# A change to a kernel

A Trainium2 kernel in raw Bass. Each change is traced through the code before it is run; then its result is given, and at the end why.

## The inputs

The reference program's inputs, by name, type and shape:

~~~text
x: float32 [6250, 128]
src: int32 [106250]
dst: int32 [106250]
edge_attr_20: float32 [106250, 20]
edge_weight: float32 [106250]
L0_gnn_W: float32 [128, 128]
L0_gnn_b: float32 [128]
L0_gnn_gamma: float32 [128]
L0_gnn_beta: float32 [128]
L1_gnn_W_in2f: float32 [128, 128]
L1_gnn_W_f1: float32 [128, 20]
L1_gnn_b_f1: float32 [128]
L1_gnn_W_f2: float32 [128, 128]
L1_gnn_b_f2: float32 [128]
L1_gnn_W_o1: float32 [128, 128]
L1_gnn_b_o1: float32 [128]
L1_gnn_W_o2: float32 [128, 128]
L1_gnn_b_o2: float32 [128]
L2_gnn_theta_w: float32 [4, 128, 128]
L2_gnn_theta_b: float32 [4, 128]
L2_gnn_phi_w: float32 [4, 128, 128]
L2_gnn_phi_b: float32 [4, 128]
L3_gnn_W1: float32 [128, 128]
L3_gnn_b1: float32 [128]
L3_gnn_W2: float32 [128, 128]
L3_gnn_b2: float32 [128]
~~~

## The kernel

This version passes the check below. Parts that the changes do not touch are left out, as marked.

~~~python
import concourse.bass as bass
from concourse import mybir
from contextlib import ExitStack
P = 128
N = 6250
E = 106250
F = 128
K_ATTR = 20
NT = -(-N // P)
N_PAD = NT * P
GROUP = 7
SIZES = [6] * 7 + [5, 2]
STARTS = [sum(SIZES[:g]) for g in range(len(SIZES))]
NG = len(SIZES)
GN = GROUP * P
UNROLL = 32
HALF = 16
T = -(-E // (P * UNROLL)) * UNROLL
ITERS = T // UNROLL
E_PAD = P * T
FULL = E // T
REST = E - FULL * T
SLOTS = 32
BUFS = 4
# ... lines 25 to 32 left out
BIG = 1.0e38
EPS = 1e-5
ALPHA = 0.01
# ... lines 36 to 55 left out
def pieces(n, per):
    return [(t, min(per, n - t)) for t in range(0, n, per)]
def gnn_kernel(nc, x, src, dst, edge_attr, edge_weight, w0, b0, gamma, beta, w_in2f, w_f1, b_f1,
               w_f2, b_f2, w_o1, b_o1, w_o2, b_o2, theta_w, theta_b, phi_w, phi_b, w1, b1, w2, b2, out):
    f32, i32, u32, bf16 = mybir.dt.float32, mybir.dt.int32, mybir.dt.uint32, mybir.dt.bfloat16
# ... lines 61 to 65 left out
    with ctx:
        def sb(name, shape, dt=f32):
            return ctx.enter_context(nc.sbuf_tensor(name, shape, dt))
        def dram(name, shape, dt=f32):
            return nc.dram_tensor(name, shape, dt, kind="Internal").ap()
        cleared = []
        def sem(name, phase=True):
            s = ctx.enter_context(nc.semaphore(name))
            if phase:
                cleared.append(s)
            return s
        def wait(eng, s, value):
            if not isinstance(value, int) or value > 0:
                eng.wait_ge(s, value)
        def hold(eng, s, value):
            if not isinstance(value, int) or value > 0:
                eng.wait_ge(s, value)
                if not isinstance(value, int):
                    eng.sem_inc(held[eng.engine], 1)
        table = dram("table", (N_PAD, F))
        run_rows = dram("run_rows", (E_PAD + 2, F))
        fill_rows = dram("fill_rows", (E_PAD + N_PAD, F))
        attr_pad = dram("attr_pad", (E_PAD, K_ATTR))
# ... lines 89 to 94 stand in the diff
        fill_view = fill_rows[0:E_PAD, :].rearrange("(p t) f -> p (t f)", t=T)
        XF = sb("XF", [P, NT * F])
        TF = sb("TF", [P, NT * F])
        X = XF[:, :].rearrange("p (t f) -> p t f", t=NT)
        TBL = TF[:, :].rearrange("p (t f) -> p t f", t=NT)
        BASE = sb("BASE", [P, NT, F])
# ... lines 101 to 111 left out
        iota_p = sb("iota_p", [P, 1])
        iota_bf = sb("iota_bf", [P, P], bf16)
        iota_i = sb("iota_i", [P, P], i32)
        iota_pi = sb("iota_pi", [P, 1], i32)
        Z = sb("Z", [P, NT * F // 2])
        zeros = Z[:, 0:HALF * F]
        neutral = sb("neutral", [2, F])
# ... lines 119 to 124 stand in the diff
            v = WORK[:, k * (T + 8):k * (T + 8) + T + 1]
            return v if dt == f32 else v.bitcast(dt)
        SRC, DP, LOI, HII = (field(k, i32) for k in range(4))
        SRC_LO, SRC_HI, DSTF = (field(k) for k in range(4, 7))
# ... lines 129 to 133 left out
        idx_sum = sb("idx_sum", [P, NT], i32)
        idx_max = sb("idx_max", [P, NT], i32)
        idx_first = sb("idx_first", [P, NT], i32)
# ... lines 137 to 143 stand in the diff
        CHAIN = sb("CHAIN", [P, P])
        CONT_R = sb("CONT_R", [P, P])
        CHAIN_R = sb("CHAIN_R", [P, P])
        upper = CONT_R
# ... lines 148 to 154 stand in the diff
        raw = NR[:, :, :, :].rearrange("p a b f -> p (a b) f")
        stats = sb("stats", [P, 2 * NG, 6])
# ... lines 157 to 159 left out
        WT = sb("WT", [P, 2, F])
# ... lines 161 to 165 left out
        WE = sb("WE", [P, LAYERS, 2 * F])
# ... lines 167 to 195 left out
        def gsl(g, first=0, n=None):
            a = STARTS[g] + first
            return slice(a, a + (SIZES[g] if n is None else n))
        def group_rows(ap, g):
            return ap[gsl(g).start * P:gsl(g).stop * P, :].rearrange("(t p) f -> p t f", p=P)
        def bank(i, n=1):
            return banks[i // 2][:, i % 2 * 512:(i % 2 + n) * 512]
# ... lines 203 to 207 left out
        loads_s, loads_a, consts = sem("loads_s"), sem("loads_a"), sem("consts")
        order_v, order_p, order_a = sem("order_v"), sem("order_p"), sem("order_a")
        pe_done, cp_done = sem("pe_done"), sem("cp_done")
        blocks_ready, blocks_out = sem("blocks_ready"), sem("blocks_out")
        hot, counted = sem("hot"), sem("counted")
        blanked, picked = sem("blanked"), sem("picked")
        ht_scaled, ht_turned = sem("ht_scaled"), sem("ht_turned")
        src_turned, src_sb = sem("src_turned"), sem("src_sb")
        staged, reduced = sem("staged"), sem("reduced")
        stored = [sem(f"stored{i}") for i in range(BUFS)]
        zeroed = [sem(f"zeroed{i}") for i in range(2)]
        rows_in = [sem(f"rows_in{i}") for i in range(2)]
        fill_in = [sem(f"fill_in{i}") for i in range(2)]
        attr_in = [sem(f"attr_in{i}") for i in range(2)]
        acc_in = [sem(f"acc_in{i}") for i in range(2)]
        spread, compared = sem("spread"), sem("compared")
        attr_turned, attr_sb = sem("attr_turned"), sem("attr_sb")
        hidden, gelu_done, filtered = sem("hidden"), sem("gelu_done"), sem("filtered")
        expanded, messaged = sem("expanded"), sem("messaged")
        summed, totalled = sem("summed"), sem("totalled")
        held = {e.engine: sem(f"held_{n}") for n, e in (("sp", nc.sync), ("pool", nc.gpsimd))}
        based, bn_ready, bn_root, bn_done = sem("based"), sem("bn_ready"), sem("bn_root"), sem("bn_done")
        rows_used, var_ready, std_ready = sem("rows_used"), sem("var_ready"), sem("std_ready")
        norm_ready, feat_ready = sem("norm_ready"), sem("feat_ready")
        turned, turned_sb = sem("turned"), sem("turned_sb")
        projected, table_ready, evicted = sem("projected"), sem("table_ready"), sem("evicted")
        table_out = sem("table_out")
        agg_turned, agg_sb, agg_projected = sem("agg_turned"), sem("agg_sb"), sem("agg_projected")
        split, rest, split_mid, split_low = sem("split"), sem("rest"), sem("split_mid"), sem("split_low")
        keys_in = [sem(f"keys_in{i}") for i in range(2)]
# ... lines 238 to 248 stand in the diff
            gathers = [0] * SLOTS
            rows = [0, 0]
            patches = 0
        total = Total()
        def clear():
            with nc.Block() as block:
                @block.sync
                def _(sp):
                    sp.sem_clear(range(cleared[0].num, cleared[-1].num + 1))
        class Steps:
            def __init__(self, eng, s):
                self.eng, self.s, self.n = eng, s, 0
            def did(self, ins):
                self.n += 1
                return ins.then_inc(self.s, 1)
            def join(self):
                wait(self.eng, self.s, self.n)
            def then(self, ins):
                self.did(ins)
                self.join()
        with nc.Block() as block:
            @block.gpsimd
            def _(pool):
                pool.memset(SRC[:, 0:T], 0).then_inc(consts, 1)
# ... lines 273 to 278 stand in the diff
                st.did(pool.iota(iota_i[:], [[1, P]], base=0, channel_multiplier=0))
                st.join()
                pool.affine_select(out=ident[:], in_=ones[:], compare_op=ALU.is_equal, fill=0.0,
                                   base=0, pattern=[[-1, P]], channel_multiplier=1)
                pool.affine_select(out=lower[:], in_=ones[:], compare_op=ALU.is_ge, fill=0.0,
                                   base=0, pattern=[[-1, P]], channel_multiplier=1)
                pool.affine_select(out=upper[:], in_=ones[:], compare_op=ALU.is_ge, fill=0.0,
                                   base=0, pattern=[[1, P]], channel_multiplier=-1)
            @block.vector
            def _(dve):
                dve.memset(X[:, NT - 1, :], 0.0).then_inc(consts, 1)
                dve.memset(zeros[:], 0.0)
                dve.memset(neutral[:], -BIG)
                dve.memset(no_node[:], float(2 * N_PAD))
                dve.memset(ones_bf[:], 1.0)
# ... lines 294 to 299 stand in the diff
                def load(o, i, single=False):
# ... lines 301 to 312 stand in the diff
                sp.dma_start(X[0:N - (NT - 1) * P, NT - 1, :], x[(NT - 1) * P:N, :]).then_inc(x_in, 16)
                sp.wait_ge(loads_s, n)
            @block.scalar
            def _(act):
                n = 0
                def load(o, i, single=False):
                    nonlocal n
                    act.dma_start(o, i, allow_slow_non_contiguous=single).then_inc(loads_a, 16)
                    n += 16
# ... lines 322 to 336 left out
        with nc.Block() as block:
            @block.tensor
            def _(pe):
                for k in range(NW):
                    wait(pe, cp_done, k - 3)
# ... lines 342 to 351 left out
                pe.wait_ge(cp_done, NW)
# ... lines 353 to 360 left out
            def _(act):
                for k in range(NW):
                    act.wait_ge(pe_done, k + 1)
                    p = bank(k % 4)[:, 0:F]
                    if k < 2:
                        last = act.copy(WT[:, k, :], p)
                    elif k in (2, 4):
                        g, lin = (WF2G, WF2L) if k == 2 else (WO2G, WO2L)
                        act.activation(g[:], p, ACT.Copy, scale=SMU_G)
                        last = act.activation(lin[:], p, ACT.Copy, scale=ALPHA)
                    elif k == 3:
                        last = act.copy(WO1[:], p)
                    else:
                        which, l = divmod(k - 5, LAYERS)
                        last = act.copy(WE[:, l, 0:F] if which == 0 else BASE[:, l, :], p)
                    last.then_inc(cp_done, 1)
# ... lines 377 to 386 left out
            def _(pool):
                for j in range(QUAD):
                    pool.tensor_copy(WB[:, j, j * K_ATTR:(j + 1) * K_ATTR], wf1[:])
                    pool.tensor_copy(WB[:, j, KA - 1:KA], cols[:, 3:4])
                pool.memset(pick_one[:, KA - 1:KA], 1.0).then_inc(order_p, 1)
                pool.tensor_copy(first_dst[:], DP[:, 1:2])
                pool.affine_select(out=G[:, 0, :], in_=ones[:], compare_op=ALU.is_equal, fill=0.0,
# ... lines 394 to 399 stand in the diff
                st.did(dve.tensor_tensor(KEEP[:], DP[:, 0:T], DP[:, 1:T + 1], ALU.is_equal))
                st.did(dve.tensor_copy(iota_p[:], iota_pi[:]))
                st.did(dve.tensor_copy(iota_bf[:], iota_i[:]))
                st.did(dve.tensor_copy(SRCF[:], SRC[:, 0:T]))
                st.did(dve.tensor_copy(DSTF[:, 0:T], DP[:, 1:T + 1]))
# ... lines 405 to 410 left out
                st.did(dve.tensor_copy(seg[:, 3:4], DSTF[:, 0:1]))
                st.did(dve.tensor_copy(seg[:, 2:3], KEEP[:, 0:1]))
                st.join()
                st.did(dve.tensor_scalar(SCAT[:], DSTF[:, 0:T], seg[:, 3:4], 0.0, ALU.is_equal, ALU.add,
                                         accum_out=seg[:, 0:1]))
# ... lines 416 to 431 stand in the diff
        OL = WORK[:, 0:BLOCKS * P // 2].bitcast(bf16)
        ohl = OL.rearrange("p (t n) -> p t n", t=BLOCKS)
        OH = WORK[:, BLOCKS * P // 2:BLOCKS * (P + NT + 1) // 2].bitcast(bf16)
# ... lines 435 to 447 left out
        def table_row(ap, column):
            return bass.IndirectOffsetOnAxis(column.bitcast(u32), 0)
        def node_stats(dve, st, g):
# ... lines 451 to 454 left out
            wait(dve, feat_ready, g - 1)
# ... lines 456 to 458 left out
            dve.tensor_single_scalar(norm[:, s, 0, 0:n], mv[:, s, 0:n, 1], EPS, ALU.add).then_inc(var_ready, 1)
        def node_scale(dve, st, g):
# ... lines 461 to 463 left out
            dve.scalar_tensor_tensor(norm[:, s, 2, 0:n], mv[:, s, 0:n, 0], -1.0, norm[:, s, 1, 0:n],
                                     ALU.mult, ALU.mult).then_inc(norm_ready, 1)
        def node_norm(act, g):
# ... lines 467 to 470 left out
            wait(act, turned, g - 1)
# ... lines 472 to 493 left out
        with nc.Block() as block:
            @block.vector
            def _(dve):
                st = Steps(dve, order_v)
                le, tile, upto, last, first, has, root, node = (tmpn[:, k, :] for k in range(8))
# ... lines 499 to 508 left out
                dve.tensor_copy(deg[:], bank(0)[:, 0:NT]).then_inc(cp_done, 1)
# ... lines 510 to 534 left out
                dve.tensor_single_scalar(bnp[:, 2:3], bnp[:, 1:2], EPS, ALU.add).then_inc(bn_ready, 1)
# ... lines 536 to 539 left out
                dve.tensor_tensor(bnp[:, 6:7], cols[:, 2:3], bnp[:, 5:6], ALU.subtract).then_inc(bn_done, 1)
                for k, tiles in enumerate(splits):
                    dve.wait_ge(rows_landed[k], 16 * len(tiles))
# ... lines 543 to 546 left out
                dve.scalar_tensor_tensor(last_pad[:, 1:NT + 1], upto, float(BLOCK), le, ALU.mult, ALU.add)\
                    .then_inc(cp_done, 1)
                dve.wait_ge(pe_done, 2)
                st.then(dve.tensor_copy(first, bank(7)[:, 0:NT]))
                dve.tensor_tensor(deg[:], last_pad[:, 1:NT + 1], first, ALU.subtract).then_inc(cp_done, 1)
                dve.wait_ge(cp_done, 3)
                dve.tensor_single_scalar(has, deg[:], 1.0, ALU.min).then_inc(order_v, 1)
                st.n += 1
# ... lines 555 to 560 stand in the diff
                        i = dve.tensor_tensor(TBL[:, gsl(g, t, n), :],
                                              bank(2 + 2 * (g % 2) + t // 4)[:, 0:n * P]
                                              .rearrange("p (t f) -> p t f", f=F),
                                              dinv[:, gsl(g, t, n)].unsqueeze(2).to_broadcast([P, n, F]), ALU.mult)
# ... lines 565 to 584 left out
            def _(pe):
                def first_product(g):
                    pe.wait_ge(feat_ready, g + 1)
                    wait(pe, turned_sb, g)
                    turn_features(pe, g, 2).then_inc(turned, 1)
                    pe.wait_ge(turned_sb, g + 1)
                    wait(pe, evicted, g)
# ... lines 592 to 600 left out
                pe.wait_ge(cp_done, 1)
# ... lines 602 to 626 left out
            def _(act):
# ... lines 628 to 653 left out
                act.wait_ge(cp_done, 3)
                act.activation(tmpn[:, 6, :], deg[:], ACT.Sqrt, bias=ones[:, 0:1]).then_inc(order_a, 1)
            @block.gpsimd
            def _(pool):
                pool.iota(KEYS_I, [[P, NT], [0, SPREAD]], base=ONE, channel_multiplier=1)
                pool.wait_ge(blocks_ready, 1)
                pool.wait_ge(blocks_out, 32)
                for k, tiles in enumerate(splits):
                    for t in tiles:
                        pool.indirect_dma_start(BLK[:, t, :], None, dst_blocks,
                                                table_row(dst_blocks, idx_first[:, t:t + 1]))\
                            .then_inc(rows_landed[k], 16)
                    total.rows[k] += 16 * len(tiles)
            @block.sync
            def _(sp):
                n = 0
                def store(o, i):
                    nonlocal n
                    sp.dma_start(o, i).then_inc(loads_s, 16)
                    n += 16
                sp.dma_start(dst_blocks[0:P * BLOCKS, :].rearrange("(p t) e -> p (t e)", p=P),
                             DSTF[:, 0:T]).then_inc(blocks_out, 16)
# ... lines 676 to 685 left out
                for g in range(NG):
                    sp.dma_start(group_rows(x_rows, g), X[:, gsl(g), :]).then_inc(x_saved, 16)
                for k in range(ACCS):
# ... lines 689 to 694 stand in the diff
                store(rows[T // P * P:T, :], keyt[0:T % P, T // P, :])
                for k in range(2):
                    rows = src_rows[k, :].rearrange("(t p) -> t p", p=P)
                    full = T // P
                    store(rows[0:full * P, :].rearrange("(b t) p -> t b p", t=P), srct[:, k, 0:full, :])
                    store(rows[full * P:T, :], srct[0:T - full * P, k, full, :])
                store_table(sp)
                sp.wait_ge(loads_s, n)
# ... lines 703 to 710 stand in the diff
                if g == 0:
                    for h in range(2):
                        pool.wait_ge(zeroed[h], 16 * ITERS)
                pool.wait_ge(table_ready, g + 1)
                for t in range(SIZES[g]):
                    k = STARTS[g] + t
                    pool.indirect_dma_start(fill_rows, table_row(fill_rows, idx_first[:, k:k + 1]),
# ... lines 718 to 753 stand in the diff
                for g in range(NG + lag):
                    if g < NG:
                        front(g)
                    if g >= lag and on_v is not None:
                        dve.wait_ge(projected, g - lag + 1)
# ... lines 759 to 766 stand in the diff
                        on_a(act, g)
                if norm_x:
                    for g in range(NG + 2):
                        if 1 <= g <= NG:
                            copy_turned(act, g - 1, 0)
                        if g < NG:
                            node_norm(act, g)
                        if g >= 2:
                            rows(g - 2)
                else:
                    for g in range(NG):
                        copy_turned(act, g, 0)
# ... lines 779 to 786 stand in the diff
                    turn_features(pe, g, 0).then_inc(turned, 1)
                    pe.wait_ge(turned_sb, g + 1)
                    wait(pe, table_ready, g - 1 if len(weights) == 1 else g)
                    if on_v is not None and on_a is not None:
                        wait(pe, based, g)
                    for k, weight in enumerate(weights):
                        for t in range(SIZES[g]):
                            first = 2 + 2 * (k if len(weights) > 1 else g % 2)
                            m = nc.tensor.matmul(bank(first + t // 4)[:, t % 4 * F:(t % 4 + 1) * F],
                                                 FT[:, g % 2, t * P:(t + 1) * P], weight,
                                                 start=True, stop=True)
# ... lines 798 to 805 stand in the diff
                store_table(sp)
                sp.wait_ge(table_out, 16 * NG)
                if save:
                    sp.wait_ge(x_saved, 16 * NG)
        def turns(k):
            return T // COLS if k < OWN else 1
        def passing(maximum, times, pbase, fill=False, back=()):
            base = [total.gathers[k] + times * (16 * turns(k)) for k in range(SLOTS)]
# ... lines 814 to 819 stand in the diff
                return products(g, 2 * (g % 3))
            def pool_part(pool):
# ... lines 822 to 835 left out
                pool.addr_align(256, max_nops=8)
                with pool.Fori(1, ROUNDS) as it:
# ... lines 838 to 847 stand in the diff
                def indices(c, b):
                    wait(act, reduced, (c - BUFS + 1) * HALF)
                    act.copy(stage[:, b, :], SRCF[:, ds(c * HALF, HALF)]).then_inc(staged, 1)
                def rows_out(m, h):
                    act.wait_ge(oh_used, m * CHUNKS)
                    wait(act, e_turned, m - 1)
# ... lines 854 to 864 left out
                for g in range(NG + 1):
                    if g < NG:
                        wait(act, split_low, g - 2)
                        for t, n, ps in rest_banks(g):
                            act.copy(ps, TBL[:, gsl(g, t, n), :])
                        act.copy(PIECES[0][:, gsl(g), :], TBL[:, gsl(g), :]).then_inc(split, 1)
# ... lines 871 to 876 left out
                act.addr_align(256, max_nops=8)
                with act.Fori(1, ROUNDS - 1) as it:
# ... lines 879 to 884 stand in the diff
                st.did(dve.tensor_copy(bank(6)[:, 0:LOW * KW], KEYS[:, 0:LOW * KW]))
                st.did(dve.tensor_copy(bank(7)[:, 0:(CHUNKS - LOW) * KW], KEYS[:, LOW * KW:CHUNKS * KW]))
# ... lines 887 to 900 left out
                def one_hot(it, h, c):
# ... lines 902 to 904 left out
                    wait(dve, oh_used, n - 1)
                    shape = [P, PART, BATCH // SPREAD, SPREAD]
                    dve.tensor_tensor(OHOT[:, (h * CHUNKS + c) % 2, :, :].rearrange("p k (a e) -> p k a e", e=SPREAD),
# ... lines 908 to 910 left out
                                      ALU.is_equal).then_inc(onehot, 1)
                def body(it, first=False, last=False):
                    for j in range(SPAN):
# ... lines 914 to 921 left out
                        elif slot >= OWN:
                            dve.wait_ge(landed[slot], base[slot] + 16)
                        else:
                            dve.wait_ge(landed[slot], base[slot] + it * 32 + 16 * (h + 1))
                        wait(dve, reduced, t)
# ... lines 927 to 938 left out
                st.then(dve.tensor_tensor(carry_t[:, 0, 1:P], bank(0)[:, 0:P - 1],
                                          (CONT_R if maximum else CONT)[:, 1:P],
                                          ALU.add if maximum else ALU.mult))
# ... lines 942 to 953 stand in the diff
                def turn_rows(m, h):
                    pe.wait_ge(e_copied, m)
# ... lines 956 to 981 left out
                nc.tensor.transpose(bank(0)[:, 0:P], RUN[:, BUFS - 1, HALF - 1, :], ident[:]).then_inc(pe_done, 1)
                pe.wait_ge(cp_done, 1)
                nc.tensor.transpose(bank(1)[:, 0:P], carry_t[:, 1, :], ident[:]).then_inc(pe_done, 1)
                pe.wait_ge(cp_done, 2)
            def sp_part(sp):
                def store(c, b, first, n):
                    hold(sp, reduced, c * HALF + first + n)
                    sp.dma_start(run_view[:, ds((c * HALF + first) * F, n * F)],
                                 RUN[:, b, first:first + n, :].rearrange("p t f -> p (t f)")).then_inc(stored[b], 16)
                def load_keys(m, h):
                    hold(sp, onehot, (m - 2) * CHUNKS)
                    sp.dma_start(EKEYS_I[:, h, :], src_keys[ds((m * COLS + OWN) * P, BATCH)]
                                 .rearrange("(a n) -> a n", a=1).to_broadcast([P, BATCH])).then_inc(keys_in[h], 16)
                def restore():
                    sp.wait_ge(oh_used, LAST * CHUNKS)
                    for g in range(NG):
                        if "table" in back:
                            sp.dma_start(TBL[:, gsl(g), :], group_rows(table, g)).then_inc(tbl_back, 16)
                        if "x" in back:
                            sp.dma_start(X[:, gsl(g), :], group_rows(x_rows, g)).then_inc(x_back, 16)
                def body(it, last=False):
                    for b in range(BUFS):
# ... lines 1004 to 1011 stand in the diff
                                .then_inc(zeroed[b % 2], 16)
                        if last and b == BUFS - 1:
                            for first, n in tail:
                                store(c, b, first, n)
# ... lines 1016 to 1021 left out
                sp.addr_align(256, max_nops=8)
# ... lines 1023 to 1043 stand in the diff
            total.patches += runs * 32
            for s in range(2):
                total.rows[s] += runs * 16 * sum(SIZES[s::2])
        def post_gcn(bias):
            def post(dve, st, g, s):
                rows = NR[:, s, 0:SIZES[g], :]
                st.then(dve.tensor_tensor(rows, rows, TBL[:, gsl(g), :], ALU.add))
                st.then(dve.tensor_tensor(rows, rows, per_node(g), ALU.mult))
                if bias is None:
                    return dve.scalar_tensor_tensor(X[:, gsl(g), :], rows, 0.0, X[:, gsl(g), :],
                                                    ALU.max, ALU.add)
                return dve.tensor_tensor(FE[:, s, 0:SIZES[g], :], rows,
                                         bias_g[:, bias, :].unsqueeze(1).to_broadcast([P, SIZES[g], F]), ALU.add)
# ... lines 1057 to 1083 left out
        layer(False, idx_sum, post_gcn(None), True, [WT[:, 1, :]], (None, plain_rows), scatter=True,
              back=("table", "x"))
        QI = UNROLL // QUAD
        attr_view = attr_pad.rearrange("(p t) k -> p (t k)", t=T)
        with nc.Block() as block:
            @block.gpsimd
            def _(pool):
                pool.indirect_dma_start(HX[:, 2 * QUAD - 1, :], None, table,
                                        bass.IndirectOffsetOnAxis(first_dst[:].bitcast(u32), 0))\
                    .then_inc(patched, 16)
# ... lines 1094 to 1110 left out
            def _(sp):
# ... lines 1112 to 1132 left out
            def _(pe):
# ... lines 1134 to 1199 left out
            def _(act):
# ... lines 1201 to 1245 left out
            def _(dve):
# ... lines 1247 to 1298 left out
        def post_edgeconv(onto_x):
            def post(dve, st, g, s):
                rows = NR[:, s, 0:SIZES[g], :]
                st.then(dve.tensor_tensor(rows, rows, BASE[:, gsl(g), :], ALU.add))
                if onto_x:
                    return dve.scalar_tensor_tensor(X[:, gsl(g), :], rows, 0.0, X[:, gsl(g), :],
                                                    ALU.max, ALU.add)
                return dve.tensor_single_scalar(FE[:, s, 0:SIZES[g], :], rows, 0.0, ALU.max)
# ... lines 1307 to 1312 left out
        with nc.Block() as block:
            @block.gpsimd
            def _(pool):
                pool.iota(KEYS_I, [[P, NT], [0, SPREAD]], base=ONE, channel_multiplier=1)
            @block.sync
            def _(sp):
                def table_rows(g):
                    save_x(sp, g, var_ready)
                    sp.wait_ge(table_ready, g + 1)
                    sp.dma_start(group_rows(table, g), TBL[:, gsl(g), :]).then_inc(table_out, 16)
                for g in range(NG):
                    s = g % 2
                    wait(sp, agg_turned, g - 1)
                    for k in range(ACCS):
                        sp.dma_start(ACC[:, s, k, 0:SIZES[g], :], group_rows(acc_dram[k], g))\
                            .then_inc(acc_in[s], 16)
                    if g >= 4:
                        table_rows(g - 4)
                for g in range(NG - 4, NG):
                    table_rows(g)
                sp.wait_ge(table_out, 16 * NG)
                sp.wait_ge(x_saved, 16 * NG)
            @block.vector
            def _(dve):
# ... lines 1337 to 1366 left out
            def _(pe):
                for g in range(NG + 2):
# ... lines 1369 to 1395 left out
                    if g < NG:
                        pe.wait_ge(gelu_done, g + 1)
                        wait(pe, evicted, g)
# ... lines 1399 to 1404 left out
            def _(act):
# ... lines 1406 to 1434 left out
        last = passing(False, 0, total.patches, back=("table", "x"))
        base = list(total.rows)
        with nc.Block() as block:
            @block.gpsimd
# ... lines 1439 to 1451 stand in the diff
                last["dve"](dve, st)
# ... lines 1453 to 1459 stand in the diff
                                              .to_broadcast([P, SIZES[g], F]), ALU.add))
                    dve.tensor_tensor(X[:, gsl(g), :], X[:, gsl(g), :], rows, ALU.add).then_inc(rows_used, 1)
            @block.scalar
            def _(act):
                last["act"](act)
            @block.tensor
            def _(pe):
                last["pe"](pe)
            @block.sync
            def _(sp):
                last["sp"](sp)
                for g in range(NG):
                    sp.wait_ge(rows_used, g + 1)
                    a, b = gsl(g).start, min(gsl(g).stop, N // P)
                    sp.dma_start(out[a * P:b * P, :].rearrange("(t p) f -> p t f", p=P), X[:, a:b, :])\
                        .then_inc(table_out, 16)
                sp.dma_start(out[N // P * P:N, :], X[0:N % P, NT - 1, :]).then_inc(table_out, 16)
                sp.wait_ge(table_out, 16 * (NG + 1))
# ... lines 1478 to 1494 left out
~~~

## The check

Each version is built for the chip and then run in the instruction-level simulator with its race detector on. The run must end, and the outputs must be finite and agree with the reference within bounds. A version can fail by a data race, a semaphore race, a deadlock, NaN or inf, wrong values, a read of memory that it has not written, or a refusal by the build. The simulator fills memory that was never written with NaN and refuses most reads of bytes that still belong to an earlier tile. The race detector takes semaphore waits and drains, with what follows from them, as order. Queue order serves between TensorE's matmuls and transposes, except in the row-tile case below; on another engine it does not order a compute instruction's write after an earlier compute instruction's read, whatever the distance. It also counts as data races, when nothing orders them, two engines on one PSUM bank and 32-partition quadrant, reads included; two matmuls from different row tiles of one tiling mode into one bank and quadrant; and two Pool instructions in which different Q7 cores both read or both write the same 16 partitions, the cores being counted from each operand's start partition. A wait on an engine's compute instruction covers its earlier compute instructions. Most reads of SBUF or PSUM bytes last written under another tensor's name are refused, padding included.

## Change 1, to the kernel above

~~~diff
--- before.py
+++ after.py
@@ -89,6 +89,7 @@
         src_rows = dram("src_rows", (2, T * P), bf16)
         src_keys = dram("src_keys", (T * P,), i16)
         x_rows = dram("x_rows", (N_PAD, F))
+        carry_rows = [dram(f"carry_rows{k}", (N_PAD + P, F)) for k in range(2)]
         dst_blocks = dram("dst_blocks", (P * BLOCKS + 1, BLOCK))
         acc_dram = [dram(f"acc{k}", (N_PAD + P, F)) for k in range(ACCS)]
         run_view = run_rows[0:E_PAD, :].rearrange("(p t) f -> p (t f)", t=T)
@@ -119,6 +120,7 @@
         no_node = sb("no_node", [1, BLOCK])
         WORK = sb("WORK", [P, 4 * HALF * F])
         RUN = WORK[:, :].rearrange("p (b t f) -> p b t f", b=BUFS, t=HALF)
+        CARRY = WORK[:, 4 * HALF * F - NT * F:].rearrange("p (t f) -> p t f", f=F)
         FILL = WORK[:, 2 * HALF * F:].rearrange("p (h t f) -> p h t f", h=2, t=HALF)
         ACC = WORK[:, 0:2 * ACCS * GROUP * F].rearrange("p (s k t f) -> p s k t f", s=2, k=ACCS, t=GROUP)
         def field(k, dt=f32):
@@ -137,7 +139,8 @@
         seg = sb("seg", [P, 4])
         rank = sb("rank", [P, 4, QUAD])
         pick = sb("pick", [P, 4, QUAD])
-        idx_patch = sb("idx_patch", [P, 1], i32)
+        idx_carry = sb("idx_carry", [P, 1], i32)
+        next_dst = sb("next_dst", [P, 1], i32)
         first_dst = sb("first_dst", [P, 1], i32)
         cont_cols = sb("cont_cols", [P, 2, P])
         CONT = sb("CONT", [P, P])
@@ -148,7 +151,8 @@
         stage = sb("stage", [P, BUFS, HALF], i32)
         G = Z[:, HALF * F:HALF * F + 8 * F].rearrange("p (a f) -> p a f", f=F)
         carry_t = sb("carry_t", [P, 2, P])
-        patch = sb("patch", [P, 2, F])
+        carried = sb("carried", [P, F])
+        unset = sb("unset", [P, F])
         NR = sb("NR", [P, 2, GROUP, F])
         FE = sb("FE", [P, 2, GROUP, F])
         FT = sb("FT", [P, 2, GN])
@@ -238,11 +242,13 @@
         onehot, oh_used = sem("onehot"), sem("oh_used")
         e_copied, e_turned = sem("e_copied"), sem("e_turned")
         x_saved, x_back, tbl_back = sem("x_saved"), sem("x_back"), sem("tbl_back")
+        carry_in = sem("carry_in")
         landed = [sem(f"landed{i}", phase=False) for i in range(SLOTS)]
         rows_landed = [sem(f"rows_landed{i}", phase=False) for i in range(2)]
         patched = sem("patched", phase=False)
         firsts = sem("firsts", phase=False)
         x_in = sem("x_in", phase=False)
+        prepared = sem("prepared", phase=False)
         added = [sem(f"added{k}", phase=False) for k in range(ACCS)]
         assert cleared[-1].num - cleared[0].num + 1 == len(cleared)
         class Total:
@@ -273,6 +279,7 @@
                 pool.memset(DP[:, 1:T + 1], N).then_inc(consts, 1)
                 pool.memset(DP[:, 0:1], -1).then_inc(consts, 1)
                 pool.memset(WEIGHT[:], 0.0).then_inc(consts, 1)
+                pool.memset(next_dst[:], -1).then_inc(consts, 1)
                 st = Steps(pool, order_p)
                 st.did(pool.memset(ones[:], 1.0))
                 st.did(pool.iota(iota_pi[:], [[1, 1]], base=0, channel_multiplier=1))
@@ -294,6 +301,7 @@
                 dve.memset(pick_one[:], 0.0)
                 dve.memset(WB[:], 0.0)
                 dve.memset(AF[:], 1.0)
+                dve.memset(TF[:, :], -BIG)
             @block.sync
             def _(sp):
                 n = 0
@@ -301,12 +309,14 @@
                     nonlocal n
                     sp.dma_start(o, i, allow_slow_non_contiguous=single).then_inc(loads_s, 16)
                     n += 16
-                sp.wait_ge(consts, 5)
+                sp.wait_ge(consts, 6)
                 cut = FULL // 16 * 16
                 for o, i in [(DP[:, 1:T + 1], dst), (SRC[:, 0:T], src), (WEIGHT[:, :], edge_weight)]:
                     load(o[0:cut, :], i[0:cut * T].rearrange("(p t) -> p t", t=T))
                     load(o[cut:FULL, :], i[cut * T:FULL * T].rearrange("(p t) -> p t", t=T))
                     load(o[FULL:FULL + 1, 0:REST], i[FULL * T:E].rearrange("(p t) -> p t", p=1))
+                load(next_dst[0:FULL - 1, :], dst[T:FULL * T].rearrange("(p t) -> p t", t=T)[:, 0:1], True)
+                load(next_dst[FULL - 1:FULL, :], dst[FULL * T:FULL * T + 1].rearrange("(p t) -> p t", p=1))
                 load(DP[1:FULL + 1, 0:1], dst[0:FULL * T].rearrange("(p t) -> p t", t=T)[:, T - 1:T], True)
                 sp.dma_start(X[:, 0:NT - 1, :], x[0:(NT - 1) * P, :].rearrange("(t p) f -> p t f", p=P))\
                     .then_inc(x_in, 16)
@@ -394,6 +404,11 @@
                                    base=1, pattern=[[-1, P]], channel_multiplier=1)
                 pool.affine_select(out=G[:, 1, :], in_=ones[:], compare_op=ALU.is_ge, fill=0.0,
                                    base=1 - P, pattern=[[-1, P]], channel_multiplier=1)
+            @block.sync
+            def _(sp):
+                view = carry_rows[1].rearrange("(p t) f -> p (t f)", p=P)
+                sp.dma_start(view[:, 0:NT * F], TF[:, :]).then_inc(prepared, 16)
+                sp.dma_start(view[:, NT * F:], TF[:, 0:F]).then_inc(prepared, 16)
             @block.vector
             def _(dve):
                 st = Steps(dve, order_v)
@@ -416,16 +431,20 @@
                 st.did(dve.tensor_single_scalar(LOI[:, 0:T], SRC[:, 0:T], P - 1, ALU.bitwise_and))
                 st.join()
                 st.did(dve.tensor_single_scalar(seg[:, 1:2], seg[:, 0:1], float(T), ALU.is_equal))
-                st.did(dve.tensor_scalar(seg[:, 3:4], iota_p[:], float(T), -1.0, ALU.mult, ALU.add))
+                st.did(dve.tensor_copy(seg[:, 3:4], next_dst[:]))
                 st.did(dve.tensor_copy(SRC_LO[:, 0:T], LOI[:, 0:T]))
                 st.join()
                 st.did(dve.tensor_tensor(SRC_HI[:, 0:T], SRCF[:], SRC_LO[:, 0:T], ALU.subtract))
-                st.did(dve.tensor_tensor(seg[:, 3:4], seg[:, 3:4], seg[:, 0:1], ALU.add))
+                st.did(dve.tensor_tensor(seg[:, 3:4], seg[:, 3:4], DSTF[:, 0:1], ALU.is_equal))
+                st.did(dve.tensor_single_scalar(seg[:, 0:1], iota_p[:], float(N_PAD), ALU.add))
                 st.did(dve.tensor_single_scalar(SCAT[:], SRCF[:], float(ONE), ALU.add))
                 st.did(dve.tensor_copy(cont_cols[:, 0, :], seg[:, 2:3].to_broadcast([P, P])))
                 st.did(dve.tensor_copy(cont_cols[:, 1, :], seg[:, 1:2].to_broadcast([P, P])))
                 st.join()
-                dve.tensor_copy(idx_patch[:], seg[:, 3:4])
+                st.then(dve.tensor_tensor(seg[:, 0:1], seg[:, 0:1], DSTF[:, 0:1], ALU.subtract))
+                st.then(dve.tensor_tensor(seg[:, 0:1], seg[:, 0:1], seg[:, 3:4], ALU.mult))
+                st.then(dve.tensor_tensor(seg[:, 0:1], seg[:, 0:1], DSTF[:, 0:1], ALU.add))
+                dve.tensor_copy(idx_carry[:], seg[:, 0:1])
                 dve.wait_ge(cp_done, NW)
                 dve.tensor_tensor(WE[:, :, F:2 * F], BASE[:, 0:LAYERS, :], WE[:, :, 0:F], ALU.subtract)
         clear()
@@ -555,6 +574,7 @@
                 dve.wait_ge(order_a, 1)
                 st.did(dve.reciprocal(dinv[:], root))
                 st.join()
+                dve.wait_ge(prepared, 32)
                 for g in range(NG):
                     dve.wait_ge(ht_turned, g + 1)
                     for t, n in pieces(SIZES[g], 4):
@@ -689,6 +709,9 @@
                     rows = acc_dram[k].rearrange("(p t) f -> p (t f)", p=P)
                     for a, w in pieces((NT + 1) * F, HALF * F):
                         store(rows[:, a:a + w], zeros[:, 0:w])
+                rows = carry_rows[0].rearrange("(p t) f -> p (t f)", p=P)
+                for a, w in pieces((NT + 1) * F, HALF * F):
+                    store(rows[:, a:a + w], zeros[:, 0:w])
                 sp.wait_ge(src_sb, 3 * TB)
                 rows = src_keys.rearrange("(t p) -> t p", p=P)
                 store(rows[0:T // P * P, :].rearrange("(b t) p -> t b p", t=P), keyt[:, 0:T // P, :])
@@ -703,8 +726,23 @@
                 sp.wait_ge(x_saved, 16 * NG)
                 sp.wait_ge(table_out, 16 * NG)
         clear()
-        def update(block, index, base, post, norm_x, weights, finish, before=None, scatter=False, save=False):
-            before = before or {}
+        def run_ends(pool, index, g):
+            wait(pool, rows_used, g - 1)
+            for t in range(SIZES[g]):
+                k = STARTS[g] + t
+                pool.indirect_dma_start(NR[:, g % 2, t, :], None, run_rows,
+                                        table_row(run_rows, index[:, k:k + 1])).then_inc(rows_landed[g % 2], 16)
+        def whole_rows(dve, st, g, base, index, back):
+            s = g % 2
+            if "table" in back:
+                dve.wait_ge(tbl_back, 16 * (g + 1))
+            if "x" in back:
+                dve.wait_ge(x_back, 16 * (g + 1))
+            dve.wait_ge(rows_landed[s], base[s] + 16 * sum(SIZES[s:g + 1:2]))
+            dve.wait_ge(carry_in, 16 * (g + 1))
+            rows = NR[:, s, 0:SIZES[g], :]
+            st.then(dve.tensor_tensor(rows, rows, CARRY[:, gsl(g), :], ALU.max if index is idx_max else ALU.add))
+        def update(block, index, base, post, norm_x, weights, finish, before, scatter=False, save=False, back=()):
             on_v, on_a = finish
             lag = 2 if norm_x else 1
             def firsts_out(pool, g):
@@ -718,36 +756,30 @@
                                             TBL[:, k, :], None).then_inc(firsts, 16)
             @block.gpsimd
             def _(pool):
-                if "pool" in before:
-                    before["pool"](pool)
-                if index is not None:
-                    for g in range(NG):
-                        s = g % 2
-                        wait(pool, rows_used, g - 1)
-                        for t in range(SIZES[g]):
-                            k = STARTS[g] + t
-                            pool.indirect_dma_start(NR[:, s, t, :], None, run_rows,
-                                                    table_row(run_rows, index[:, k:k + 1]))\
-                                .then_inc(rows_landed[s], 16)
-                        if scatter and g > lag:
-                            firsts_out(pool, g - lag - 1)
+                before["pool"](pool)
+                for g in range(NG):
+                    run_ends(pool, index, g)
+                    if g == 0:
+                        before["carry_out"](pool)
+                    if scatter and g > lag:
+                        firsts_out(pool, g - lag - 1)
                 if scatter:
                     for g in range(NG - lag - 1, NG):
                         firsts_out(pool, g)
+                before["carry_clear"](pool)
+                if scatter:
                     pool.wait_ge(firsts, 16 * NT)
             @block.vector
             def _(dve):
                 st = Steps(dve, order_v)
-                if "dve" in before:
-                    before["dve"](dve, st)
+                before["dve"](dve, st)
                 def front(g):
                     s = g % 2
-                    if index is not None:
-                        dve.wait_ge(rows_landed[s], base[s] + 16 * sum(SIZES[s:g + 1:2]))
-                        if not norm_x:
-                            wait(dve, turned, g - 1)
-                        post(dve, st, g, s).then_inc(rows_used, 1)
-                        dve.wait_ge(rows_used, g + 1)
+                    whole_rows(dve, st, g, base, index, back)
+                    if not norm_x:
+                        wait(dve, turned, g - 1)
+                    post(dve, st, g, s).then_inc(rows_used, 1)
+                    dve.wait_ge(rows_used, g + 1)
                     if norm_x:
                         node_stats(dve, st, g)
                         node_scale(dve, st, g)
@@ -759,8 +791,7 @@
                         on_v(dve, g - lag)
             @block.scalar
             def _(act):
-                if "act" in before:
-                    before["act"](act)
+                before["act"](act)
                 def rows(g):
                     if on_a is not None:
                         act.wait_ge(projected, g + 1)
@@ -779,8 +810,7 @@
                         rows(g)
             @block.tensor
             def _(pe):
-                if "pe" in before:
-                    before["pe"](pe)
+                before["pe"](pe)
                 for g in range(NG):
                     pe.wait_ge(feat_ready if norm_x else rows_used, g + 1)
                     wait(pe, turned_sb, g)
@@ -798,8 +828,7 @@
                     m.then_inc(projected, 1)
             @block.sync
             def _(sp):
-                if "sp" in before:
-                    before["sp"](sp)
+                before["sp"](sp)
                 if save:
                     for g in range(NG):
                         save_x(sp, g, rows_used)
@@ -814,6 +843,7 @@
             scale = RESET if maximum else KEEP
             op0, op1 = (ALU.add, ALU.max) if maximum else (ALU.mult, ALU.add)
             neutral_value = -BIG if maximum else 0.0
+            carry_dram = carry_rows[1 if maximum else 0]
             tail = ((0, 8), (8, 4), (12, 4))
             stored_all = [16 * ROUNDS] * (BUFS - 1) + [16 * (ROUNDS - 1 + len(tail))]
             def rest_banks(g):
@@ -838,10 +868,13 @@
                     body(it)
                 for b in range(BUFS):
                     pool.wait_ge(stored[b], stored_all[b])
-                pool.indirect_dma_start(patch[:, 0, :], None, run_rows, table_row(run_rows, idx_patch[:]))\
+            def carry_out(pool):
+                pool.wait_ge(cp_done, 2)
+                pool.indirect_dma_start(carry_dram, table_row(carry_dram, idx_carry[:]), carried[:], None)\
                     .then_inc(patched, 16)
-                pool.wait_ge(cp_done, 2)
-                pool.indirect_dma_start(run_rows, table_row(run_rows, idx_patch[:]), patch[:, 1, :], None)\
+            def carry_clear(pool):
+                pool.wait_ge(carry_in, 16 * NG)
+                pool.indirect_dma_start(carry_dram, table_row(carry_dram, idx_carry[:]), unset[:], None)\
                     .then_inc(patched, 16)
                 hold(pool, patched, pbase + 32)
             def act_part(act):
@@ -879,6 +912,7 @@
                     mixed(it)
                 mixed(ROUNDS - 1, last=True)
             def dve_part(dve, st):
+                dve.memset(unset[:], neutral_value)
                 st.then(dve.memset(RUN[:, BUFS - 1, HALF - 1, :], neutral_value))
                 if fill:
                     dve.memset(blank, 0.0).then_inc(blanked, 1)
@@ -942,12 +976,7 @@
                 dve.tensor_tensor_scan(carry_t[:, 1, :], (CHAIN_R if maximum else CHAIN)[:],
                                        carry_t[:, 0, :], neutral_value, op0, op1).then_inc(cp_done, 1)
                 dve.wait_ge(pe_done, 2)
-                dve.wait_ge(patched, pbase + 16)
-                dve.tensor_tensor(patch[:, 1, :], patch[:, 0, :], bank(1)[:, 0:P], op1).then_inc(cp_done, 1)
-                if "table" in back:
-                    dve.wait_ge(tbl_back, 16 * NG)
-                if "x" in back:
-                    dve.wait_ge(x_back, 16 * NG)
+                dve.tensor_copy(carried[:], bank(1)[:, 0:P]).then_inc(cp_done, 1)
                 if fill:
                     st.then(dve.memset(AF[:], 1.0))
             def pe_part(pe):
@@ -1004,8 +1033,6 @@
                         c = it * BUFS + b
                         if b % 2 == 1 and not last:
                             load_keys(it * 2 + b // 2 + 2, b // 2)
-                        if b == BUFS - 1 and last:
-                            restore()
                         if fill:
                             hold(sp, reduced, c * HALF + HALF // 2)
                             sp.dma_start(fill_view[:, ds(c * HALF * F, HALF * F)], blank)\
@@ -1023,21 +1050,23 @@
                 with sp.Fori(1, ROUNDS - 1) as it:
                     body(it)
                 body(ROUNDS - 1, last=True)
+                hold(sp, patched, pbase + 16)
+                for g in range(NG):
+                    sp.dma_start(CARRY[:, gsl(g), :], group_rows(carry_dram, g)).then_inc(carry_in, 16)
+                    if g == 0:
+                        restore()
                 for b in range(BUFS):
                     sp.wait_ge(stored[b], stored_all[b])
                     if fill:
                         sp.wait_ge(zeroed[b % 2], 16 * ITERS)
-                if "table" in back:
-                    sp.wait_ge(tbl_back, 16 * NG)
-                if "x" in back:
-                    sp.wait_ge(x_back, 16 * NG)
-            return {"pool": pool_part, "act": act_part, "dve": dve_part, "pe": pe_part, "sp": sp_part}
+            return {"pool": pool_part, "act": act_part, "dve": dve_part, "pe": pe_part, "sp": sp_part,
+                    "carry_out": carry_out, "carry_clear": carry_clear}
         def layer(maximum, index, post, norm_x, weights, finish, times=0, runs=1, scatter=False,
                   back=(), save=False):
             before = passing(maximum, times, total.patches + times * 32, scatter, back)
             base = [total.rows[s] + times * 16 * sum(SIZES[s::2]) for s in range(2)]
             with nc.Block() as block:
-                update(block, index, base, post, norm_x, weights, finish, before, scatter, save)
+                update(block, index, base, post, norm_x, weights, finish, before, scatter, save, back)
             clear()
             for k in range(SLOTS):
                 total.gathers[k] += runs * 16 * turns(k)
@@ -1439,13 +1468,9 @@
             def _(pool):
                 last["pool"](pool)
                 for g in range(NG):
-                    s = g % 2
-                    wait(pool, rows_used, g - 1)
-                    for t in range(SIZES[g]):
-                        k = STARTS[g] + t
-                        pool.indirect_dma_start(NR[:, s, t, :], None, run_rows,
-                                                table_row(run_rows, idx_sum[:, k:k + 1]))\
-                            .then_inc(rows_landed[s], 16)
+                    run_ends(pool, idx_sum, g)
+                    if g == 0:
+                        last["carry_out"](pool)
             @block.vector
             def _(dve):
                 st = Steps(dve, order_v)
@@ -1453,7 +1478,7 @@
                 for g in range(NG):
                     s = g % 2
                     rows = NR[:, s, 0:SIZES[g], :]
-                    dve.wait_ge(rows_landed[s], base[s] + 16 * sum(SIZES[s:g + 1:2]))
+                    whole_rows(dve, st, g, base, idx_sum, ("table", "x"))
                     st.then(dve.tensor_tensor(rows, rows, TBL[:, gsl(g), :], ALU.add))
                     st.then(dve.tensor_tensor(rows, rows, per_node(g), ALU.mult))
                     st.then(dve.tensor_tensor(rows, rows, bias_g[:, 1, :].unsqueeze(1)
~~~

### Trace

1. The hunks in order.
   - `carry_rows[0..1]`, DRAM, `(N_PAD + P, F)` = 6400 rows.
   - `CARRY`, a view of `WORK` columns 1920..8191.
   - `idx_patch` becomes `idx_carry`; `next_dst` is new.
   - `patch` is replaced by `carried` and `unset`.
   - Semaphores `carry_in` (cleared per phase) and `prepared` (kept).
   - Setup: `next_dst` memset and loads, `consts` wait 5 to 6, `TF` memset to `-BIG`.
   - Second block: `TF` is stored into `carry_rows[1]`, and the index arithmetic in `seg` is new.
   - Third block: a `prepared` wait before the `TBL` writes, and zero stores into `carry_rows[0]`.
   - New helpers `run_ends` and `whole_rows`; `update` always runs a pass first.
   - `carry_out` and `carry_clear` replace the gather, patch and scatter on `run_rows`.
   - `restore()` moves after the last body; the full `tbl_back` and `x_back` waits on DVE and SP go.
   - The last block uses `run_ends`, `carry_out` and `whole_rows`.

2. Setup counts. The printed `consts` increments are SRC, two of DP, WEIGHT, X and now `next_dst`: 6, the new wait. T = 26 * 32 = 832, FULL = 127, REST = 586. The first load fills `next_dst[0:126]` with dst[832], dst[1664], ..., dst[126*832], which is 126 rows for 126 partitions. The second fills row 126 from dst[127*832]. Row 127 keeps -1. All 128 rows are written before the copy into `seg[:, 3:4]`, since SP waits for all of `loads_s`.

3. Index arithmetic. `seg[:, 0:1]` is first the count, and it is read for `seg[:, 1:2]` before a join. It then becomes N_PAD + p; the chain of `st.then` gives (N_PAD + p - d) * equal + d, with d the first destination. If the next partition starts with the same node, the row is 6272 + p, a dummy; otherwise it is d. Destinations are grouped, as KEEP and the run ends assume, so partitions that start with d are adjacent and only the last writes row d: are indices repeated? They are not. Largest possible row 6398, inside 6400.

4. Initial contents. `(p t) f` with p = 128 gives t = 50. The `TF` stores cover 49 * F and then F, and both complete before `dve.wait_ge(prepared, 32)` lets DVE write `TBL`. The `TF` memset is in the preceding block. The zero stores run over 6400 columns in pieces of 2048, 2048, 2048, 256, joined by `loads_s`. `carry_in` is created before the first `phase=False` semaphore, so the cleared range stays contiguous.

5. Space. `patch` took 1024 bytes per partition; `carried` plus `unset` take 512 + 512. Only `next_dst` grows the total, by 4 bytes before padding. A total cannot be formed, and the growth is small.

6. Does `CARRY` overwrite RUN too early? It covers the tail of buffer 0 and buffers 1 to 3. SP issues the loads after `hold(sp, patched, pbase + 16)`. Pool issues `carry_out` after waiting on all `stored[b]` and on `cp_done` 2, which follows both PE transposes. The last stores and the transpose of `RUN[:, BUFS - 1, HALF - 1, :]` are therefore finished. It is also the same tensor name. Closed.

7. Does the new handshake deadlock? Pool issues the gathers for g = 0, waits for `cp_done` 2, issues `carry_out`, then gathers g = 1. For g = 2 it waits for `rows_used` 1, which needs `carry_in`, which needs `patched` from the already issued `carry_out`. `carry_clear` waits for 16 * 9 = 144 on `carry_in`, so all reads of `carry_dram` are over; its `unset` memset precedes `cp_done` 2 on DVE. `pbase + 32` closes the pass. In the final pass no clear is needed. No cycle appears.

8. Values. A node whose run crosses a partition gets its local run end from `run_rows` and the carry from `CARRY`, combined with add or max. A partition with no continuation contributes 0 or about `-BIG`, both harmless. `carry_clear` restores the neutral value for the next pass. `dve.tensor_copy(carried[:], bank(1)[:, 0:P])` reads PSUM after `pe_done` 2 and is legal. Arithmetic closes.

9. Now the counting on `carry_in`. SP runs

   `sp.dma_start(CARRY[:, gsl(g), :], group_rows(carry_dram, g)).then_inc(carry_in, 16)`

   for g = 0..8, with no wait between one load and the next; only `restore()` stands after g = 0, and its wait is on `oh_used`, not on the first load. Nine DMAs are thus in flight on one semaphore. DVE runs `dve.wait_ge(carry_in, 16 * (g + 1))`: 16 at g = 0, 80 at g = 4, 144 at g = 8. Can 16 be reached without load 0 being complete? The Trainium skill's page on DMA says that each of up to 16 engines posts its own +1 when its share lands, that engines finish independently, and that two in-flight DMAs sharing a semaphore let a wait for DMA k pass through early increments of DMA k + 1. For example, 15 engines finish load 0 and one of them also finishes its share of load 1: the count is 16 while one engine's partitions of group 0 are missing. Only the wait for 144 is unambiguous.

10. Is anything else ordering these loads? Sharing the SP queue does not: the Trainium skill's DMA page denies completion order between DMAs of one queue. The neighbouring `rows_landed` wait concerns Pool's gathers of `run_rows`. So DVE's read of `CARRY[:, gsl(g), :]` at g = 0 has no other guard.

11. The same question for `tbl_back` and `x_back`. The old waits were for 16 * NG = 144, the total, which only full completion can meet. The new ones, `dve.wait_ge(tbl_back, 16 * (g + 1))` and its `x_back` twin, take partial counts over nine loads each, issued in `restore()` with no wait between. With `back` set they precede the `carry_in` wait. The same mixing applies to `TBL` and `X`.

12. Comparison with other partial counts in the printed code. `rows_landed[s]` and `acc_in[s]` alternate two semaphores, and the next use of one waits on `rows_used` or `agg_turned` for the group that used it before, so one group at a time is outstanding there. `table_out`, `x_saved` and `firsts` are waited for at their totals. The new waits have no such fence.

13. Weighing. Indices, initial rows, aliasing and the handshake close. The partial waits on `carry_in`, `tbl_back` and `x_back` can each be met by increments of different DMAs, on every pass that uses them. The data accesses behind them are unordered as a consequence, but the ambiguous wait itself is met first. The forecast is a semaphore race; a plain data race report is the next likeliest.

Verdict before the run: it fails with a semaphore race (chance of passing: 22 in 100).

### Result

The version failed with a semaphore race.

~~~text
SemaphoreRace: DVE (I-3269) waits for semaphore $177 tbl_back >= 16, which can be met by SP (I-4675) (incremented it to 16) and also by SP (I-4683) (incremented it to 80): on hardware the wait may pass after either.
~~~

## Trying a fix

Step 11 found it: `restore()` issues nine `tbl_back` loads unfenced, so DVE's `tbl_back >= 16` can be met by SP I-4675 (to 16) or I-4683, the fifth load (to 80). `x_back` shares it; step 9 gives `carry_in`. All three waits need the total, 144.

~~~diff
--- before.py
+++ after.py
@@ -736,9 +736,9 @@
             s = g % 2
             if "table" in back:
-                dve.wait_ge(tbl_back, 16 * (g + 1))
+                dve.wait_ge(tbl_back, 16 * NG)
             if "x" in back:
-                dve.wait_ge(x_back, 16 * (g + 1))
+                dve.wait_ge(x_back, 16 * NG)
             dve.wait_ge(rows_landed[s], base[s] + 16 * sum(SIZES[s:g + 1:2]))
-            dve.wait_ge(carry_in, 16 * (g + 1))
+            dve.wait_ge(carry_in, 16 * NG)
             rows = NR[:, s, 0:SIZES[g], :]
             st.then(dve.tensor_tensor(rows, rows, CARRY[:, gsl(g), :], ALU.max if index is idx_max else ALU.add))
~~~

A wait for 144 counts every increment of its semaphore, so no load can stand in for another. No deadlock follows: SP issues all loads after `patched` and `oh_used`, neither of which needs `rows_used`. DVE also covers every restore before the phase is cleared. No space is added. The remaining risk is a fault that the first message hid, such as the earlier gathers into `NR` or an alias in left-out lines; a pass is the likelier outcome. Chance of passing: 80 in 100.

The patched version passed the check.

The pass confirms that waits for 144 on `tbl_back`, `x_back` and `carry_in` are unambiguous and bring no deadlock; the patched version was not run on a chip. The patch cures the fault but adds more order than needed: group 0 on DVE now waits for the loads of all nine groups, so the overlap of DVE's first groups with later loads is given up. The total is thus not the only cure, as the try had it: by the same rule a semaphore for each load in flight would keep the waits per group. The three edits were not tested singly.

## Why change 1 failed

The rule is on the Trainium skill's page on DMA: each engine posts its own +1, and with two DMAs in flight on one semaphore a wait can pass on the later one's early increments. Before the change, the total of 16 * NG protected the `tbl_back` and `x_back` loads; `carry_in` is new. The page reports stale reads from this on trn2, so results on a chip could be wrong: DVE could add `TBL` rows that had not landed. This kernel on a chip: not run.

The trace in hindsight. The forecast was right. Step 9 decided it, and step 11 carried the same reasoning to `tbl_back`, which the message names. DVE meets it first, because `whole_rows` waits for `tbl_back` before `x_back` and `carry_in` when "table" is in `back`. The result confirms step 11. The message did not reach the waits on `carry_in` and `x_back`; the patched version takes all three at their total. The data race ranked second in step 13 is not reported.

To carry over. When a wait for the total of several DMAs on one semaphore is split into waits for partial counts, check whether DMAs that a partial wait does not count can be in flight together with those it counts; if so, its count does not tell which have landed.
